# A change to a kernel

A Trainium2 kernel in Tile for eight cores. Each change is traced through the code before it is run; then its result is given, and at the end why.

## The inputs

From the reference program:

~~~python
kernel_name = 'mk_flamingo_gated_d1_seqx_r4_ab5aec'
~~~

The reference program's inputs, by name, type and shape, before any split over the cores:

~~~text
x: bfloat16 [4, 512, 512]
ctx_2048: bfloat16 [4, 1024, 512]
g_xattn: bfloat16 [1]
g_ffn: bfloat16 [1]
L0_xattn_wq: bfloat16 [512, 512]
L0_xattn_bq: bfloat16 [512]
L0_xattn_wkv: bfloat16 [1024, 512]
L0_xattn_bkv: bfloat16 [1024]
L0_xattn_wp: bfloat16 [512, 512]
L0_xattn_bp: bfloat16 [512]
L0_ffn_gate_w: bfloat16 [512, 1536]
L0_ffn_up_w: bfloat16 [512, 1536]
L0_ffn_down_w: bfloat16 [1536, 512]
L0_ffn_gate_scale: bfloat16 [1536]
L0_ffn_up_scale: bfloat16 [1536]
L0_ffn_down_scale: bfloat16 [512]
~~~

## The kernel

This version passes the check below.

~~~python
from contextlib import ExitStack
import concourse.bass as bass
from concourse import mybir
from concourse.libnrt import PhysicalAddress, get_dma_mask_from_physical
from concourse.masks import make_identity
from concourse.replica_groups import logical_to_physical_core_id
FP = mybir.dt.float32
BF = mybir.dt.bfloat16
U16 = mybir.dt.uint16
I32 = mybir.dt.int32
ACT = mybir.ActivationFunctionType
ALU = mybir.AluOpType
AX = mybir.AxisListType
PSUM = bass.MemoryType.PSUM
SUM_LO, SUM_HI = 1e-20, 1e25
MAGIC = 12582912.0
SCALE = 1.0 / (32.0 ** 0.5)
ALL8 = ("core_a", "core_b", "hbm")
BATCH = ("core_a", "core_b")
def input_shard_spec():
    return {
        "x": (BATCH, "hbm", None),
        "ctx_2048": (BATCH, "hbm", None),
        "L0_xattn_wq": ("hbm", None),
        "L0_xattn_bq": ("hbm",),
        "L0_xattn_wp": (ALL8, None),
        "L0_ffn_gate_w": (BATCH, "hbm"),
        "L0_ffn_up_w": (BATCH, "hbm"),
        "L0_ffn_down_w": (None, ALL8),
        "L0_ffn_gate_scale": ("hbm",),
        "L0_ffn_up_scale": ("hbm",),
        "L0_ffn_down_scale": (ALL8,),
    }
def _phys(arm, r):
    return logical_to_physical_core_id(arm.logical - arm.logical % 8 + r, arm.node_id_4)
def _target(arm, r):
    ph = _phys(arm, r)
    pa = PhysicalAddress.from_phys(ph, node_id=arm.node_id_4)
    return dict(
        pid=pa.pnc,
        routing_id=pa.rid,
        dma_engine_mask=get_dma_mask_from_physical(arm.pa.phys, ph),
    )
def _count(arm, src, dst):
    return bin(get_dma_mask_from_physical(_phys(arm, src), _phys(arm, dst))).count("1")
def kernel(tc, ins, outs):
    nc = tc.nc
    out = outs[0]
    V, S, G, T = nc.vector, nc.scalar, nc.gpsimd, nc.tensor
    POOL = mybir.EngineType.Pool
    with ExitStack() as st:
        sb = st.enter_context(tc.tile_pool(name="sb", bufs=1))
        wk = st.enter_context(tc.tile_pool(name="wk", bufs=2))
        pp = st.enter_context(tc.tile_pool(name="pp", bufs=4))
        ps = st.enter_context(tc.tile_pool(name="ps", bufs=1, space=PSUM))
        def s_tile():
            return ps.tile([128, 2, 512], FP, tag="s", bufs=2, name="s")
        def b_tile(dt=FP):
            return ps.tile([128, 512] if dt == FP else [128, 1024], dt, tag="b", bufs=3, name="b")
        ctx_sb = sb.tile([128, 4, 512], BF, name="ctx_sb")
        cv = ins["ctx_2048"].rearrange("a (t p) c -> p (a t) c", p=128)
        x_sb = sb.tile([128, 2, 512], BF, name="x_sb")
        xv = ins["x"].rearrange("a (t p) c -> p (a t) c", p=128)
        wq_sb = sb.tile([128, 2, 512], BF, name="wq_sb")
        wkv_sb = sb.tile([128, 4, 512], BF, name="wkv_sb", tag="wkv_sb")
        S.dma_start(out=ctx_sb[:, 0:2], in_=cv[:, 0:2])
        nc.sync.dma_start(out=x_sb[:, 0], in_=xv[:, 0])
        wqv = ins["L0_xattn_wq"].rearrange("(t p) c -> p t c", p=128)
        nc.sync.dma_start(out=wq_sb[:, 0], in_=wqv[:, 0])
        S.dma_start(out=ctx_sb[:, 2:4], in_=cv[:, 2:4])
        spid = nc.sync.partition_id()
        h256 = (spid % 2) * 256
        wkv = ins["L0_xattn_wkv"]
        bkv = ins["L0_xattn_bkv"]
        bk_sb = sb.tile([128, 2], BF, name="bk_sb")
        bq_sb = sb.tile([128, 2], BF, name="bq_sb")
        bv_b = sb.tile([128, 256], BF, name="bv_b")
        bp_b = sb.tile([128, 512], BF, name="bp_b")
        g_b = sb.tile([128, 2], BF, name="g_b")
        wp_sb = sb.tile([64, 512], BF, name="wp_sb")
        gud = sb.tile([128, 2304], BF, name="gud")
        sc_b = sb.tile([128, 1600], BF, name="sc_b")
        nc.sync.dma_start(out=wkv_sb[:, 0:2], in_=wkv[bass.ds(h256, 256), :].rearrange("(t p) c -> p t c", p=128))
        nc.sync.dma_start(out=bk_sb[:], in_=bkv[bass.ds(h256, 256)].rearrange("(t p) -> p t", p=128))
        nc.sync.dma_start(out=bq_sb[:], in_=ins["L0_xattn_bq"].rearrange("(t p) -> p t", p=128))
        nc.sync.dma_start(out=wq_sb[:, 1], in_=wqv[:, 1])
        nc.sync.dma_start(out=wkv_sb[:, 2:4], in_=wkv[bass.ds(h256 + 512, 256), :].rearrange("(t p) c -> p t c", p=128))
        nc.sync.dma_start(out=x_sb[:, 1], in_=xv[:, 1])
        nc.sync.dma_start(out=gud[:, 0:768], in_=ins["L0_ffn_gate_w"][:, :])
        nc.sync.dma_start(out=gud[:, 768:1536], in_=ins["L0_ffn_up_w"][:, :])
        nc.sync.dma_start(out=sc_b[:, 0:768], in_=ins["L0_ffn_gate_scale"][:].partition_broadcast(128))
        nc.sync.dma_start(out=sc_b[:, 768:1536], in_=ins["L0_ffn_up_scale"][:].partition_broadcast(128))
        nc.sync.dma_start(out=wp_sb[:], in_=ins["L0_xattn_wp"][:, :])
        nc.sync.dma_start(out=gud[:, 1536:2304].rearrange("p (c o) -> p c o", c=12),
                          in_=ins["L0_ffn_down_w"].rearrange("(c p) o -> p c o", p=128))
        nc.sync.dma_start(out=sc_b[:, 1536:1600], in_=ins["L0_ffn_down_scale"][:].partition_broadcast(128))
        nc.sync.dma_start(out=g_b[:, 1:2], in_=ins["g_ffn"][:].partition_broadcast(128))
        nc.sync.dma_start(out=g_b[:, 0:1], in_=ins["g_xattn"][:].partition_broadcast(128))
        nc.sync.dma_start(out=bv_b[:], in_=bkv[bass.ds(h256 + 512, 256)].partition_broadcast(128))
        nc.sync.dma_start(out=bp_b[:], in_=ins["L0_xattn_bp"][:].partition_broadcast(128))
        ms = tc.manual_schedule(engines={mybir.EngineType.PE, mybir.EngineType.Activation, mybir.EngineType.DVE, mybir.EngineType.Pool})
        ms.__enter__()
        junk = sb.tile([128, 512], BF, name="junk")
        V.memset(junk[:], 1.0)
        warm = sb.tile([128, 1], FP, name="warm")
        V.memset(warm[:], 0.0)
        S.activation(warm[:], warm[:], ACT.Tanh)
        ident = sb.tile([128, 128], BF, name="ident")
        make_identity(nc, ident[:])
        ones = sb.tile([128, 1], BF, name="ones")
        V.memset(ones[:], 1.0)
        magic = sb.tile([128, 1], FP, name="magic")
        V.memset(magic[:], MAGIC)
        onef = sb.tile([128, 1], FP, name="onef")
        V.memset(onef[:], 1.0)
        mhalf = sb.tile([128, 1], FP, name="mhalf")
        V.memset(mhalf[:], -0.5)
        tg = sb.tile([128, 2], FP, name="tg")
        bkf = sb.tile([128, 2], FP, name="bkf")
        bqf = sb.tile([128, 2], FP, name="bqf")
        ctxS = sb.tile([128, 4, 512], BF, name="ctxS")
        ctxR = sb.tile([128, 4, 512], BF, name="ctxR")
        xT = [sb.tile([128, 4, 128], BF, name=f"xT{t}") for t in range(2)]
        xR = [sb.tile([128, 4, 128], BF, name=f"xR{t}") for t in range(2)]
        payp = sb.tile([128, 4, 64], BF, name="payp")
        payg = sb.tile([128, 1536], BF, name="payg")
        payd = sb.tile([128, 12, 64], BF, name="payd")
        allp = sb.tile([128, 8, 256], BF, name="allp")
        allg = sb.tile([128, 8, 1536], BF, name="allg")
        alld = sb.tile([128, 8, 768], BF, name="alld")
        oS = [sb.tile([128, 256], BF, name=f"oS{t}") for t in range(2)]
        og = [sb.tile([128, 512], BF, name=f"og{t}") for t in range(2)]
        oR = [o[:, 256:512] for o in og]
        fin = [sb.tile([128, 512], BF, name=f"fin{t}") for t in range(2)]
        land0 = sb.tile([128, 8, 512], BF, name="land0")
        land1 = [sb.tile([128, 8, 256], BF, name=f"land1{t}") for t in range(2)]
        oS2 = [sb.tile([128, 256], BF, name=f"oS2{t}") for t in range(2)]
        og2 = [sb.tile([128, 512], BF, name=f"og2{t}") for t in range(2)]
        oR2 = [o[:, 256:512] for o in og2]
        fin2 = [sb.tile([128, 512], BF, name=f"fin2{t}") for t in range(2)]
        land2 = [sb.tile([128, 8, 512], BF, name=f"land2{t}") for t in range(2)]
        bad1 = sb.tile([1, 16], FP, name="bad1")
        bad8 = sb.tile([1, 8, 16], FP, name="bad8")
        cc = st.enter_context(tc.collective(
            replica_groups=[list(range(8))],
            shared_outs=[ctxR[:], xR[0][:], xR[1][:], allp[:], allg[:], alld[:], oR[0], oR[1],
                         land0[:], land1[0][:], land1[1][:],
                         bad8[:], oR2[0], oR2[1], land2[0][:], land2[1][:]],
            sems=16,
        ))
        s_c, s_x0, s_x1, s_wp, s_wg, s_wd, s_o0, s_o1, s_f0, s_f1, s_f2, s_bad, s_p0, s_p1, s_g0, s_g1 = cc.sems
        def pair_send(dst, src, sem):
            for arm in tc.SwitchCoreId([POOL]):
                me = arm.logical % 8
                cc.remote_dma(dst, src, remote_sem=sem, **_target(arm, me ^ 1))
                cc.wait_inc(sem, _count(arm, me ^ 1, me), acquire=[dst])
        def transpose4(dst, src_blocks, copier):
            n = src_blocks[0].shape[0]
            p = b_tile(BF)
            for k in range(4):
                T.transpose(p[:, k * n:(k + 1) * n], src_blocks[k], ident[:n, :n])
            copier(dst, p[:, 0:4 * n].rearrange("p (k n) -> p k n", k=4))
        def vcopy(o, i):
            V.tensor_copy(o, i)
        def acopy(o, i):
            S.activation(o, i, ACT.Copy)
        def ctx_tile(t):
            transpose4(ctxS[:, :, t * 128:(t + 1) * 128], [ctx_sb[:, t, k * 128:(k + 1) * 128] for k in range(4)], acopy)
        def ln_stats(src, tag):
            stt = wk.tile([128, 6], FP, name=f"st{tag}", tag="bnst")
            V.bn_stats(stt[:], src)
            return ln_rstd(stt[:], tag)
        def ln_rstd(stt, tag):
            mv = sb.tile([128, 2], FP, name=f"mv{tag}")
            V.bn_aggr(mv[:], stt)
            ve = sb.tile([128, 1], FP, name=f"ve{tag}")
            V.tensor_scalar(ve[:], mv[:, 1:2], 1e-5, None, op0=ALU.add)
            rstd = sb.tile([128, 1], FP, name=f"rstd{tag}")
            G.tensor_tensor(rstd[:], ve[:], mhalf[:], op=ALU.pow)
            return mv[:, 0:1], rstd
        def quant(dst, src, scl, sx, first=None, rest=None):
            rest = rest or V
            n, w = src.shape[0], src.shape[1]
            a = wk.tile([128, 512], FP, name="qa", tag="qa")
            if first is S:
                S.activation(a[:n, :w], src, ACT.Identity, bias=magic[:n], scale=scl)
            else:
                V.tensor_scalar(a[:n, :w], src, scl, MAGIC, op0=ALU.mult, op1=ALU.add)
            b = wk.tile([128, 512], FP, name="qb", tag="qb")
            rest.tensor_scalar(b[:n, :w], a[:n, :w], MAGIC + 127.0, MAGIC - 127.0, op0=ALU.min, op1=ALU.max)
            if sx is None:
                rest.tensor_scalar(dst, b[:n, :w], MAGIC, None, op0=ALU.subtract)
            else:
                rest.tensor_scalar(dst, b[:n, :w], MAGIC, sx, op0=ALU.subtract, op1=ALU.mult)
        xst = {}
        def x_stats(t):
            mean, rstd = ln_stats(x_sb[:, t], f"x{t}")
            xc = wk.tile([128, 512], FP, name="xc", tag="xc")
            V.tensor_scalar(xc[:], x_sb[:, t], mean, None, op0=ALU.subtract)
            am = sb.tile([128, 1], FP, name=f"am{t}")
            V.tensor_reduce(am[:], xc[:], axis=AX.X, op=ALU.max, apply_absolute_value=True)
            xst[t] = rstd, xc, am
        def x_quant(t):
            rstd, xc, am = xst[t]
            sx = sb.tile([128, 1], FP, name=f"sx{t}")
            V.tensor_scalar(sx[:], am[:], rstd[:], 1.0 / 127.0, op0=ALU.mult, op1=ALU.mult)
            V.tensor_scalar(sx[:], sx[:], 1e-8, None, op0=ALU.max)
            iv = sb.tile([128, 1], FP, name=f"iv{t}")
            V.reciprocal(iv[:], sx[:])
            V.tensor_scalar(iv[:], iv[:], rstd[:], None, op0=ALU.mult)
            xd = wk.tile([128, 512], BF, name="xd", tag="xd")
            quant(xd[:], xc[:], iv[:], sx[:])
            xst[t] = xd
        def x_out(t):
            transpose4(xT[t][:], [xst[t][:, k * 128:(k + 1) * 128] for k in range(4)], vcopy)
            pair_send(xR[t][:], xT[t][:], (s_x0, s_x1)[t])
        wqT = sb.tile([128, 4, 256], BF, name="wqT")
        wqs, wqi, wqd = [], [], []
        def wq_stats(j):
            am = sb.tile([128, 1], FP, name=f"wam{j}")
            V.tensor_reduce(am[:], wq_sb[:, j], axis=AX.X, op=ALU.max, apply_absolute_value=True)
            sw = sb.tile([128, 1], FP, name=f"wqs{j}")
            V.tensor_scalar(sw[:], am[:], 1.0 / 127.0, 1e-8, op0=ALU.mult, op1=ALU.max)
            iv = sb.tile([128, 1], FP, name=f"wiv{j}")
            V.reciprocal(iv[:], sw[:])
            wqs.append(sw)
            wqi.append(iv)
        def wq_quant(j, rest):
            wd = sb.tile([128, 512], BF, name=f"wd{j}")
            quant(wd[:], wq_sb[:, j], wqi[j][:], None, S if j == 0 else V, rest)
            wqd.append(wd)
        def wq_out(j):
            transpose4(wqT[:, :, j * 128:(j + 1) * 128], [wqd[j][:, k * 128:(k + 1) * 128] for k in range(4)], vcopy)
        wkvT = sb.tile([128, 4, 512], BF, name="wkvT")
        def wkv_tile(t, copier):
            transpose4(wkvT[:, :, t * 128:(t + 1) * 128], [wkv_sb[:, t, k * 128:(k + 1) * 128] for k in range(4)], copier)
        kT = [sb.tile([128, 1024], BF, name=f"kT{j}") for j in range(2)]
        qT = [sb.tile([128, 4, 128], BF, name=f"qT{j}") for j in range(2)]
        vS = sb.tile([128, 8, 8, 33], BF, name="vS")
        G.memset(vS[:, :, :, 32:33], 1.0)
        def ctx_rhs(half, k):
            return (ctxS, ctxR)[half][:, k, :]
        def k_proj(j, half, act):
            p = b_tile()
            for k in range(4):
                T.matmul(p[:], wkvT[:, k, j * 128:(j + 1) * 128], ctx_rhs(half, k), start=(k == 0), stop=(k == 3))
            o = kT[j][:, half * 512:(half + 1) * 512]
            if act:
                S.activation(o, p[:], ACT.Identity, bias=bkf[:, j:j + 1])
            else:
                V.tensor_scalar(o, p[:], bkf[:, j:j + 1], None, op0=ALU.add)
        def q_proj(j, slot):
            src = (xT[0], xR[0], xR[1], xT[1])[slot]
            p = b_tile()
            for k in range(4):
                T.matmul(p[:, 0:128], wqT[:, k, j * 128:(j + 1) * 128], src[:, k, :], start=(k == 0), stop=(k == 3))
            V.tensor_scalar(qT[j][:, slot, :], p[:, 0:128], wqs[j][:], bqf[:, j:j + 1], op0=ALU.mult, op1=ALU.add)
        def v_proj(kp, act):
            p = b_tile()
            for i in range(2):
                half, kk = kp // 2, (kp % 2) * 2 + i
                for k in range(4):
                    T.matmul(p[:, i * 256:(i + 1) * 256], ctx_rhs(half, k)[:, kk * 128:(kk + 1) * 128], wkvT[:, k, 256:512],
                             start=(k == 0), stop=(k == 3))
            o = vS[:, 2 * kp:2 * kp + 2, :, 0:32]
            i = p[:].rearrange("p (c h d) -> p c h d", c=2, h=8)
            if act:
                S.activation(o, i, ACT.Copy)
            else:
                V.tensor_copy(o, i)
        eb = sb.tile([128, 2304], U16, name="eb")
        em = eb[:].bitcast(BF)
        def prep_exp(lo, hi):
            V.tensor_scalar(eb[:, lo:hi], gud[:, lo:hi].bitcast(U16), 0x7F80, None, op0=ALU.bitwise_and)
            V.tensor_scalar(em[:, lo:hi], em[:, lo:hi], 2.0 ** -6, 1.5 * 2.0 ** 20, op0=ALU.max, op1=ALU.mult)
        def round_e4m3(E, lo, hi):
            t1 = wk.tile([128, 768], FP, name="t1", tag="t1")
            E.tensor_tensor(t1[:], gud[:, lo:hi], em[:, lo:hi], op=ALU.add)
            t2 = wk.tile([128, 768], FP, name="t2", tag="t2")
            E.tensor_tensor(t2[:], t1[:], em[:, lo:hi], op=ALU.subtract)
            return t2
        def bcast(dst, src, sem):
            inc = cc.remote_dma_broadcast_einops(dst[:], src, remote_sem=sem, repeat="R p f -> S p R f")
            cc.wait_inc(sem, inc, acquire=[dst[:]])
        def prep_half(E, lo):
            t2 = round_e4m3(E, lo, lo + 768)
            E.tensor_tensor(payg[:, lo:lo + 768], t2[:], sc_b[:, lo:lo + 768], op=ALU.mult)
        def prep_down():
            t2 = round_e4m3(G, 1536, 2304)
            ds2 = sb.tile([128, 64], FP, name="ds2")
            V.tensor_scalar(ds2[:], sc_b[:, 1536:1600], tg[:, 1:2], 0.5, op0=ALU.mult, op1=ALU.mult)
            G.tensor_tensor(payd[:], t2[:].rearrange("p (k i) -> p k i", k=12),
                            ds2[:].unsqueeze(1).broadcast_to([128, 12, 64]), op=ALU.mult)
        def wp_quant():
            am = sb.tile([64, 1], FP, name="wpam")
            V.tensor_reduce(am[:], wp_sb[:], axis=AX.X, op=ALU.max, apply_absolute_value=True)
            sw = sb.tile([64, 1], FP, name="wps")
            V.tensor_scalar(sw[:], am[:], 1.0 / 127.0, 1e-8, op0=ALU.mult, op1=ALU.max)
            iv = sb.tile([64, 1], FP, name="wpiv")
            V.reciprocal(iv[:], sw[:])
            wd = sb.tile([64, 512], BF, name="wpd", tag="wd0")
            quant(wd[:], wp_sb[:], iv[:], sw[:])
            xst["wp"] = wd
        def wp_out():
            transpose4(payp[:], [xst["wp"][:, k * 128:(k + 1) * 128] for k in range(4)], vcopy)
            bcast(allp, payp[:].rearrange("p k n -> p (k n)"), s_wp)
        def gate_w(k, c, base):
            o = base + (c % 6) * 128
            return allg[:, 2 * k + c // 6, o:o + 128]
        def down_w(c, r0, r1):
            return alld[:, r0:r1, c * 64:(c + 1) * 64]
        tiles = [(sl, hp, half) for sl in range(4) for half in range(2) for hp in range(4)]
        s_of, p_of, o_of = {}, {}, {}
        def qk(n):
            sl, hp, half = tiles[n]
            j, r0 = hp // 2, (hp % 2) * 64
            s = s_tile()
            for kk in range(4):
                for hh in range(2):
                    r = r0 + 32 * hh
                    T.matmul(s[:, hh, kk * 128:(kk + 1) * 128],
                             kT[j][r:r + 32, half * 512 + kk * 128: half * 512 + (kk + 1) * 128],
                             qT[j][r:r + 32, sl, :], start=True, stop=True, tile_position=(r, 0))
            s_of[n] = s
        def ex(n):
            p = pp.tile([128, 2, 512], BF, name="p", tag="p")
            S.activation(p[:], s_of.pop(n)[:], ACT.Exp, scale=SCALE)
            p_of[n] = p
        def o_tile():
            return ps.tile([128, 512], FP, tag="o", bufs=1, name="o")
        def o_view(t):
            return t[:, 0:264].rearrange("p (h d) -> p h d", h=8)
        def dummy(t, cols, start=False):
            w = 512 if start else 128
            for _ in range(cols // w):
                T.matmul(t[:, 512 - w:512], junk[:, 0:128], junk[:, 0:w], start=start, stop=True, skip_group_check=True)
        def scale_rows(dst, op, rc):
            t = wk.tile([128, 256], FP, name="on", tag="on")
            V.tensor_tensor(t[:].rearrange("p (h d) -> p h d", h=8), op[:, :, 0:32],
                            rc.unsqueeze(2).broadcast_to([128, 8, 32]), op=ALU.mult)
            V.tensor_tensor(dst, t[:], bv_b[:], op=ALU.add)
        def pv(n):
            sl, hp, half = tiles[n]
            if n % 8 == 0:
                o_of[sl] = o_tile()
            op, p = o_view(o_of[sl]), p_of.pop(n)
            for hh in range(2):
                for kk in range(4):
                    hd = hp * 2 + hh
                    T.matmul(op[:, hd, :], p[:, hh, kk * 128:(kk + 1) * 128], vS[:, half * 4 + kk, hd, :],
                             start=(n % 8 == 0 and hh == 0 and kk == 0), stop=(half == 1 and kk == 3), skip_group_check=True)
        sums = sb.tile([128, 4, 8], FP, name="sums")
        def bad_rows():
            ok = sb.tile([128, 32], FP, name="ok")
            fl = sums[:].rearrange("p s h -> p (s h)")
            V.tensor_scalar(ok[:], fl, SUM_LO, None, op0=ALU.is_ge)
            V.scalar_tensor_tensor(ok[:], fl, SUM_HI, ok[:], op0=ALU.is_le, op1=ALU.mult)
            okm = sb.tile([128, 1], FP, name="okm")
            V.tensor_reduce(okm[:], ok[:], axis=AX.X, op=ALU.min)
            bad = sb.tile([128, 1], BF, name="bad")
            V.tensor_scalar(bad[:], okm[:], -1.0, 1.0, op0=ALU.mult, op1=ALU.add)
            V.memset(bad1[:], 0.0)
            return bad
        def bad_send(bad):
            pc = o_tile()
            T.matmul(pc[0:1, 0:1], bad[:], ones[:], start=True, stop=True)
            V.tensor_copy(bad1[:, 0:1], pc[0:1, 0:1])
            inc = cc.remote_dma_broadcast_einops(bad8[:], bad1[:], remote_sem=s_bad, repeat="R p f -> S p R f")
            cc.wait_inc(s_bad, inc, acquire=[bad8[:]])
        def bad_sum():
            nbad = sb.tile([1, 1], I32, name="nbad")
            tot = sb.tile([1, 1], FP, name="tot")
            V.tensor_reduce(tot[:], bad8[:], axis=AX.XY, op=ALU.add)
            V.tensor_copy(nbad[:], tot[:])
            return nbad
        ocs = {}
        def norm_copy(sl):
            oc = ocs[sl] = wk.tile([128, 8, 33], FP, name="oc", tag="oc")
            V.tensor_copy(oc[:], o_view(o_of[sl]))
        def norm(sl, dst):
            oc = ocs[sl]
            rc = wk.tile([128, 8], FP, name="rc", tag="rc")
            V.reciprocal(rc[:], oc[:, :, 32])
            scale_rows(dst, oc, rc[:])
            V.tensor_copy(sums[:, sl, :], oc[:, :, 32])
        def norm_last(sl, dst):
            op = o_view(o_of[sl])
            rc = wk.tile([128, 8], FP, name="rc", tag="rc")
            V.reciprocal(rc[:], op[:, :, 32])
            scale_rows(dst, op, rc[:])
            S.activation(sums[:, sl, :], op[:, :, 32], ACT.Copy)
        wr = {}
        mode = {"late": False, "tail": False, "hold": False, "go": False}
        def wp_rel():
            wpr = wr[0] = sb.tile([128, 4, 512], BF, name="wpr", tag="wkv_sb")
            hh = (wr["pid"] % 2) * 128
            src = allp
            for i in range(2):
                for e in range(2):
                    off = (hh + e * 64) if i == 0 else (128 - hh + e * 64)
                    G.tensor_copy(wpr[:, 2 * i + e, :].rearrange("p (r o) -> p r o", r=8), src[:, :, bass.ds(off, 64)])
        def block(t, og, dst, v=""):
            am2 = sb.tile([128, 2], FP, name=f"oam2{v or t}")
            for i in ((0, 1) if t == 0 else (1, 0)):
                V.tensor_reduce(am2[:, i:i + 1], og[:, i * 256:(i + 1) * 256], axis=AX.X, op=ALU.max, apply_absolute_value=True)
                yield 0
            so = sb.tile([128, 1], FP, name=f"so{v or t}")
            V.tensor_tensor(so[:], am2[:, 0:1], am2[:, 1:2], op=ALU.max)
            V.tensor_scalar(so[:], so[:], 1.0 / 127.0, 1e-8, op0=ALU.mult, op1=ALU.max)
            iv = sb.tile([128, 1], FP, name=f"oiv{v or t}")
            V.reciprocal(iv[:], so[:])
            yield 0
            oq = wk.tile([128, 512], BF, name="oq", tag="xd")
            quant(oq[:], og[:], iv[:], None)
            V.tensor_scalar(so[:], so[:], tg[:, 0:1], None, op0=ALU.mult)
            yield 0
            yield 0
            oT = sb.tile([128, 4, 128], BF, name=f"oT{v or t}", tag=f"oT{0 if v else t}")
            transpose4(oT[:], [oq[:, k * 128:(k + 1) * 128] for k in range(4)], vcopy)
            yield 512
            yield 0
            nh = 2 if t else 1
            cw = [slice(h * 512 // nh, (h + 1) * 512 // nh) for h in range(nh)]
            x1 = sb.tile([128, 512], FP, name=f"x1{v or t}", tag=f"x1{0 if v else t}")
            stt = wk.tile([128, 2, 6], FP, name=f"stx{v or t}", tag="bnst2")
            pr = [b_tile() for _ in cw]
            for h, cols in enumerate(cw):
                for k in range(4):
                    T.matmul(pr[h][:, cols], oT[:, k, :], wr[0][:, k, cols], start=(k == 0), stop=(k == 3))
            for h, cols in enumerate(cw):
                V.scalar_tensor_tensor(x1[:, cols], pr[h][:, cols], so[:], xb[t][:, cols], op0=ALU.mult, op1=ALU.add)
            yield 2048
            for h, cols in enumerate(cw):
                V.bn_stats(stt[:, h, :], x1[:, cols])
            mean, rstd = ln_rstd(stt[:, 0:nh, :], f"f{v or t}")
            yield 0
            xn = wk.tile([128, 512], BF, name="xn", tag="xd")
            V.tensor_scalar(xn[:], x1[:], mean, rstd[:], op0=ALU.subtract, op1=ALU.mult)
            yield 0
            xnT = sb.tile([128, 4, 128], BF, name=f"xnT{v or t}", tag=f"xnT{0 if v else t}")
            transpose4(xnT[:], [xn[:, k * 128:(k + 1) * 128] for k in range(4)], vcopy)
            yield 512
            yield 0
            fu = sb.tile([128, 12, 128], BF, name=f"fu{v or t}", tag=f"fu{0 if v else t}")
            for g in range(3):
                at = 3 if t == 0 and g == 0 else 1
                if mode["late"]:
                    s = ps.tile([128, 512], FP, tag="s", bufs=2, name="sg")
                    pw = (s[:], b_tile()[:])
                else:
                    pw = (b_tile()[:], b_tile()[:])
                for w, base in ((0, 0), (1, 768)):
                    for c4 in range(4):
                        for k in range(4):
                            T.matmul(pw[w][:, c4 * 128:(c4 + 1) * 128], gate_w(k, g * 4 + c4, base), xnT[:, k, :],
                                     start=(k == 0), stop=(k == 3))
                        if c4 == at and w == 1 and mode["late"] and t == 0:
                            th = pp.tile([128, 512], FP, name="th", tag="p")
                            S.activation(th[:], pw[0], ACT.Tanh, scale=0.5)
                            tt = wk.tile([128, 512], FP, name="tt", tag="t2")
                            if g == 2:
                                V.scalar_tensor_tensor(tt[:], th[:], 1.0, pw[0], op0=ALU.add, op1=ALU.mult)
                                yield 512
                                continue
                            gs = pp.tile([128, 512], FP, name="gs", tag="p")
                            S.activation(gs[:], pw[0], ACT.Copy)
                            S.activation(th[:], th[:], ACT.Identity, bias=onef[:])
                            G.tensor_tensor(tt[:], th[:], gs[:], op=ALU.mult)
                        elif c4 == at and w == 1:
                            th = wk.tile([128, 512], FP, name="th", tag="qa")
                            S.activation(th[:], pw[0], ACT.Tanh, scale=0.5)
                            tt = wk.tile([128, 512], FP, name="tt", tag="qb")
                            V.scalar_tensor_tensor(tt[:], th[:], 1.0, pw[0], op0=ALU.add, op1=ALU.mult)
                        if c4 == 3 and w == 1 and mode["late"] and t == 0:
                            us = wk.tile([128, 512], FP, name="us", tag="t1")
                            S.activation(us[:], pw[1], ACT.Copy)
                            G.tensor_tensor(fu[:, g * 4:(g + 1) * 4, :].rearrange("p c n -> p (c n)"), us[:], tt[:], op=ALU.mult)
                        elif c4 == 3 and w == 1:
                            V.tensor_tensor(fu[:, g * 4:(g + 1) * 4, :].rearrange("p c n -> p (c n)"), pw[1], tt[:], op=ALU.mult)
                        yield 512
            yield -1
            ph = [b_tile() for _ in range(nh)]
            for c0, c1 in (((0, 8), (8, 12)) if t else ((0, 12),)):
                for h in range(nh):
                    cols = slice(h * 512 // nh, (h + 1) * 512 // nh)
                    for c in range(c0, c1):
                        T.matmul(ph[h][:, cols], fu[:, c, :], down_w(c, h * 8 // nh, (h + 1) * 8 // nh), start=(c == 0), stop=(c == 11))
                        if c < 11:
                            yield 512 // nh
                    if c1 == 12:
                        V.tensor_tensor(dst[:, cols], ph[h][:, cols], x1[:, cols], op=ALU.add)
                        yield 1
        def final_send(land, src, sem):
            for arm in tc.SwitchCoreId([POOL]):
                me = arm.logical % 8
                cc.remote_dma(land[:, me, :], src, remote_sem=sem, **_target(arm, 0))
                if me == 0:
                    cc.wait_inc(sem, sum(_count(arm, r, 0) for r in range(8)), acquire=[land[:]])
        def store(land, t, cols):
            with tc.If(spid == 0):
                nc.sync.dma_start(out=out.rearrange("b n c -> (b n) c").rearrange("(r q p) c -> q p r c", r=8, q=2)[t][:, :, cols],
                                  in_=land[:])
        own0, own1 = og[0][:, 0:256], og[1][:, 0:256]
        xb = []
        def run(gens, budget):
            done = 0
            while gens and done < budget and not (mode["tail"] and mode["hold"]):
                c = next(gens[0], None)
                if c is None:
                    gens.pop(0)
                elif c == 0:
                    break
                elif c < 0:
                    mode["hold"] = mode["tail"] and not mode["go"]
                else:
                    done += c
            return done
        wt = o_tile()
        dummy(wt, 3072, True)
        ctx_tile(0)
        ctx_tile(1)
        x_stats(0)
        wq_stats(0)
        dummy(wt, 512, True)
        ctx_tile(2)
        ctx_tile(3)
        pair_send(ctxR[:], ctxS[:], s_c)
        x_quant(0)
        V.tensor_copy(bkf[:], bk_sb[:])
        V.tensor_copy(bqf[:], bq_sb[:])
        dummy(wt, 1024, True)
        wkv_tile(0, acopy)
        wq_quant(0, V)
        k_proj(0, 0, True)
        wkv_tile(1, acopy)
        x_out(0)
        wq_out(0)
        wkv_tile(2, acopy)
        wkv_tile(3, acopy)
        k_proj(1, 0, True)
        wq_stats(1)
        wq_quant(1, V)
        dummy(wt, 1024, True)
        q_proj(0, 0)
        wq_out(1)
        qk(0)
        qk(1)
        prep_exp(0, 768)
        prep_half(G, 0)
        def late_consts():
            for t in range(2):
                b = sb.tile([128, 512], FP, name=f"xb{t}")
                V.scalar_tensor_tensor(b[:], bp_b[:], tg[:, 0:1], x_sb[:, t], op0=ALU.mult, op1=ALU.add)
                xb.append(b)
        def first(n):
            if n == 0:
                v_proj(0, False)
                prep_exp(768, 1536)
                x_stats(1)
                prep_half(G, 768)
            elif n == 1:
                k_proj(1, 1, True)
                v_proj(1, False)
                x_quant(1)
            elif n == 2:
                S.activation(tg[:], g_b[:], ACT.Tanh)
                v_proj(2, False)
            elif n == 3:
                v_proj(3, False)
                x_out(1)
                bcast(allg, payg[:], s_wg)
            elif n == 4:
                q_proj(0, 1)
                q_proj(1, 1)
                prep_exp(1536, 2304)
                return 1024
            elif n == 5:
                wp_quant()
                prep_down()
            elif n == 8:
                wp_out()
                wr["pid"] = G.partition_id()
                bcast(alld, payd[:].rearrange("p k i -> p (k i)"), s_wd)
                late_consts()
                return 256
            elif n in (11, 12):
                for j in range(2):
                    q_proj(j, n - 9)
                return 1024
            return 0 if n > 4 else 2048
        gens = []
        blk1 = block(1, og[1], fin[1])
        for n in range(34):
            if n < 32:
                ex(n)
            if n == 0:
                k_proj(0, 1, True)
                q_proj(1, 0)
            if n + 2 < 32:
                qk(n + 2)
            m = n - 2
            done = first(n)
            if m >= 0:
                pv(m)
                if m == 16:
                    gens.append(block(0, og[0], fin[0]))
                if m == 23:
                    norm_copy(2)
                if m == 29:
                    mode["late"] = True
                if m not in (29, 30):
                    done += run(gens, 1024 - done)
                if m in (29, 30):
                    pass
                elif m == 23:
                    dummy(b_tile(), 1024 - done, True)
                else:
                    dummy(o_of[tiles[m][0]], (1024 if m % 8 == 7 or m in (24, 25) else 768 if m > 25 else 512) - done)
                if m in (7, 15):
                    norm_copy(m // 8)
                if m == 7:
                    norm(0, own0)
                if m == 15:
                    norm(1, oS[0][:])
                    pair_send(oR[0], oS[0][:], s_o0)
                    wp_rel()
                if m == 25:
                    norm(2, oS[1][:])
                    pair_send(oR[1], oS[1][:], s_o1)
                if m == 29:
                    next(blk1)
        norm_last(3, own1)
        mode["tail"] = True
        wt = o_tile()
        run(gens, 2560)
        budgets = [2560, 1024, 512, 0, 1536, 2560, 2560, 1024]
        sent, bad = 0, None
        while True:
            c = next(blk1, None)
            if c is None:
                break
            if c == 0 and budgets:
                if len(budgets) == 3:
                    mode["hold"], mode["go"] = False, True
                want = budgets.pop(0)
                got = run(gens, want)
                if got < want and len(budgets) < 4:
                    dummy(wt, min(1024, want - got), True)
            if not gens and not sent:
                sent = 1
                final_send(land0, fin[0][:], s_f0)
            if len(budgets) == 3 and bad is None:
                bad = bad_rows()
            if len(budgets) == 2 and bad is not True:
                bad_send(bad)
                bad = True
                wt = o_tile()
            if c == 1:
                if sent == 1:
                    final_send(land1[0], fin[1][:, 0:256], s_f1)
                else:
                    final_send(land1[1], fin[1][:, 256:512], s_f2)
                sent += 1
        nbad = bad_sum()
        store(land0, 0, slice(0, 512))
        store(land1[0], 1, slice(0, 256))
        store(land1[1], 1, slice(256, 512))
        ms.__exit__(None, None, None)
        def exact(sl, dst):
            op = o_view(o_tile())
            for hd in range(8):
                j, r = hd // 4, (hd % 4) * 32
                s = s_tile()
                for half in range(2):
                    T.matmul(s[:, half, :], qT[j][r:r + 32, sl, :], kT[j][r:r + 32, half * 512:(half + 1) * 512],
                             start=True, stop=True, tile_position=(r, 0))
                mx = wk.tile([128, 1], FP, name="mx", tag="mx")
                V.tensor_reduce(mx[:], s[:], axis=AX.XY, op=ALU.max)
                V.tensor_scalar(mx[:], mx[:], -SCALE, None, op0=ALU.mult)
                p = pp.tile([128, 2, 512], BF, name="p", tag="p")
                S.activation(p[:], s[:], ACT.Exp, bias=mx[:], scale=SCALE)
                tp = b_tile(BF)
                for kc in range(8):
                    T.transpose(tp[:, kc * 128:(kc + 1) * 128], p[:, kc // 4, (kc % 4) * 128:(kc % 4 + 1) * 128], ident[:])
                pT = pp.tile([128, 8, 128], BF, name="pT", tag="p")
                V.tensor_copy(pT[:].rearrange("p k q -> p (k q)"), tp[:])
                for kc in range(8):
                    T.matmul(op[:, hd, :], pT[:, kc, :], vS[:, kc, hd, :], start=(kc == 0 and hd == 0), stop=(kc == 7),
                             skip_group_check=True)
            rc = wk.tile([128, 8], FP, name="rc", tag="rc")
            V.reciprocal(rc[:], op[:, :, 32])
            scale_rows(dst, op, rc[:])
        flag = nc.values_load(nbad[0:1, 0:1], min_val=0, max_val=1024)
        with tc.If(flag > 0):
            exact(1, oS2[0][:])
            pair_send(oR2[0], oS2[0][:], s_p0)
            exact(2, oS2[1][:])
            pair_send(oR2[1], oS2[1][:], s_p1)
            exact(0, og2[0][:, 0:256])
            exact(3, og2[1][:, 0:256])
            for t, sem in ((0, s_g0), (1, s_g1)):
                for _ in block(t, og2[t], fin2[t], "x"):
                    pass
                final_send(land2[t], fin2[t][:], sem)
                store(land2[t], t, slice(0, 512))
~~~

## The check

Each version is built for the chip and then run in the instruction-level simulator with its race detector on. The run must end, and the outputs must be finite and agree with the reference within bounds. A version can fail by a data race, a semaphore race, a deadlock, NaN or inf, wrong values, a read of memory that it has not written, or a refusal by the build. The simulator fills memory that was never written with NaN and refuses most reads of bytes that still belong to an earlier tile. Tile gives a tile its slot at its first write; tiles of one tag take their slots in the order in which the code first writes them, while other ready work may be reordered; a deadlock over slots is found when the kernel is built.

## Change 1, to the kernel above

~~~diff
--- before.py
+++ after.py
@@ -633,7 +633,7 @@
         mode["tail"] = True
         wt = o_tile()
         run(gens, 2560)
-        budgets = [2560, 1024, 512, 0, 1536, 2560, 2560, 1024]
+        budgets = [2560, 1024, 512, 0, 1024, 2560, 2560, 1024]
         sent, bad = 0, None
         while True:
             c = next(blk1, None)
~~~

### Trace

1. The diff has one hunk. The fifth entry of `budgets` goes from 1536 to 1024. No buffer, bank, semaphore, shape or tag is named, but the list decides how far `run(gens, want)` drives block 0 between the zero yields of `blk1`. It therefore moves instructions on `b` and `fu`, and affects when `gens` empties.

2. Yields of block 0: five zeros, 512, 0, 2048, 0, 0, 512, 0. Then come 3 × 2 × 4 = 24 yields of 512 in the `fu` loop (the `continue` for g == 2 also yields 512), one -1, eleven yields of 512 for c = 0..10 in the `ph` loop, and `yield 1` after the add into `dst`.

3. Main loop trips. Block 0 is appended at m = 16. m = 16 to 20 each end on a zero. m = 21 takes 512 then 0; m = 22 takes 2048; m = 23 and 24 take zeros; m = 25 takes 512 then 0. m = 26, 27 and 28 take two `fu` yields each (6). m = 29 and 30 do not run it. m = 31 takes two more (8). After the loop, `run(gens, 2560)` takes five (13).

4. Zeros of `blk1`: the first is spent by `next(blk1)` at m = 29. Eight remain: second reduce, `so`, quant, the extra one, after the `oT` transpose, after `bn_stats`, after `xn`, after the `xnT` transpose. Eight budgets match eight zeros, so the list is empty after the last one.

5. Running the old list: 2560 gives 18, 1024 gives 20, 512 gives 21, 0 gives 21, 1536 gives 24. The next 2560 passes -1 with `go` True, so no hold, and takes five `ph` yields. The next 2560 takes five more (10). The last 1024 takes c = 10 (512), then c = 11, the add and `yield 1` (513), and then exhausts the generator. `gens` is popped and `final_send(land0, ...)` follows. The old list fits.

6. Running the new list: 21 as before, then 1024 gives 23. The 2560 takes the 24th `fu` yield, passes -1 and takes four `ph` yields. The next 2560 reaches nine. The last 1024 takes c = 9 and c = 10, which is done = 1024. `done < budget` is false and `run` returns with the generator suspended after c = 10. `gens` still holds block 0.

7. Could something drive it later? The one remaining `run` call needs `c == 0 and budgets`; `budgets` is empty, and after its `xnT` zero `blk1` yields only 512, -1, 256 and 1. No `run` follows the loop. So the c = 11 matmul and the add into `fin[0]` are never emitted.

8. Does the delayed `fu` work jam the slots first? With `b` at three, g2's up tile keeps one slot, the `oT` transpose takes another, and `pr[0]` the third; `pr[1]` takes the transpose's slot after `vcopy`. The held tile's last copy is issued without needing a later slot. `ph` then takes a freed `pr` slot; its accessors end at c = 10, so it can be released. No cycle is visible.

9. Consequence for the sends: `if not gens and not sent` is never true, so `sent` stays 0. The first `yield 1` of `blk1` comes after the write of `fin[1][:, 0:256]`. With `sent == 0` the else arm runs: `final_send(land1[1], fin[1][:, 256:512], s_f2)`. Those 256 columns have no writer yet; the add for h = 1 is emitted afterwards. The second `yield 1` then sends columns 0:256 to `land1[0]`.

10. `land0` gets no send and no `wait_inc`, yet `store(land0, 0, slice(0, 512))` still reads it on core 0. No line anywhere else writes `land0`. Two reads therefore touch unwritten bytes: the second half of `fin[1]` and all of `land0`.

11. Half of the output comes from a buffer nobody writes, and another quarter from columns read before their write. This is fixed by the emitted program, not by timing, so it holds on every schedule. The forecast is a read of never-written memory. The rival label is NaN in the output, since unwritten memory is filled with NaN; the cause met first is the read itself.

Verdict before the run: it reads memory that it has not written, or goes out of bounds (chance of passing: 2 in 100).

### Result

The version read memory that it had not written, or went out of bounds.

~~~text
concourse.bass_interp.WorkerFailure: Worker process crashed during simulation: 1 (exit code 1)
Worker 1 raised RuntimeError: Attempt to read data for sbuf tensor land0_182 (id: 45) accessed memory that's uninitialized
~~~

## Trying a fix

Steps 6 and 10 found this fault: the budgets end one `yield 512` early, so `gens` never empties. `land0_182` in worker 1's message is the `land0` that nothing sends to and `store` reads. The repair must supply 512 more before `budgets` runs out; the last entry keeps the fifth at 1024.

~~~diff
--- before.py
+++ after.py
@@ -634,5 +634,5 @@
         wt = o_tile()
         run(gens, 2560)
-        budgets = [2560, 1024, 512, 0, 1024, 2560, 2560, 1024]
+        budgets = [2560, 1024, 512, 0, 1024, 2560, 2560, 1536]
         sent, bad = 0, None
         while True:
~~~

The last run now takes c = 9 and c = 10, then c = 11 with the add, reaching 1025, and exhausts the generator below 1536. `final_send(land0, ...)` precedes the first `yield 1` of `blk1`, which restores all three sends. The 511 left over issues no dummy matmul. The `b` slot order up to c = 10 is that of the failing version, which was built. The remaining risk is a slot or race fault after c = 10, which looks small. Chance of passing: 94 in 100.

The patched version passed the check.

The run confirms that block 0 now finishes and `land0` is sent; it does not show the patched version on a chip, where it was not run. The patch cures the fault and keeps the fifth entry at 1024, moving the 512 to the last entry. "The repair must supply 512 more" is false: two more, a last entry of 1026, would let `run` pass `yield 1` (1025) and exhaust the generator. Nor is a `yield 512` left over in the failing version: after c = 10 only `yield 1` and the `next` that returns `None` remain.

## Why change 1 failed

The rule that decides the case is in `run`: `while gens and done < budget` stops once the budget is met, and `gens` is popped only by one further `next` that returns `None`. So the last budget has to exceed the sum of the yields left in the generator, the final `yield 1` included.

Before the change, 1536 kept the count one 512 step ahead, and the last entry had only 513 to take.

The refusal is the simulator's rule against reading unwritten memory; the missing write is in the code. A chip would be harmed (not run): half of `out` would be whatever SBUF held in `land0`, and another quarter whatever it held in `fin[1][:, 256:512]` before the add.

The trace in hindsight. Steps 6 and 7 decided it, and they hold: the count to exactly 1024 after c = 10, and no later `run`.

Step 8's "takes a freed `pr` slot" is a guess about which slot. Its doubt about a jam is settled by the patched version, which keeps the same fifth entry and passes.

Step 9's second fault, sending `fin[1][:, 256:512]` before its add, is real in the code but not reported. The patched version lacks it, because `sent` is already 1 at the first `yield 1` of `blk1`. That the store met its read first is likely because no write and no announced count of `land0` holds it back.

To carry over. When a budget driving a Python generator at build time shrinks, count the yields to the end, including the last `next` that exhausts it. Then check which sends depend on the emptied list.
